# A change to a kernel

A Trainium2 kernel in raw Bass for eight cores. Each change is traced through the code before it is run; then its result is given, and at the end why.

## The inputs

From the reference program:

~~~python
kernel_name = 'mk_conv_seq_d4_conv_nchw16_3e5210'
~~~

The reference program's inputs, by name, type and shape, before any split over the cores:

~~~text
x: float32 [8, 16, 512, 512]
L0_conv_w1: float32 [16, 16, 3, 3]
L0_conv_b1: float32 [16]
L0_conv_w2: float32 [16, 16, 3, 3]
L0_conv_b2: float32 [16]
L1_conv_w1: float32 [16, 16, 3, 3]
L1_conv_b1: float32 [16]
L1_conv_w2: float32 [16, 16, 3, 3]
L1_conv_b2: float32 [16]
L2_conv_w1: float32 [16, 16, 3, 3]
L2_conv_b1: float32 [16]
L2_conv_w2: float32 [16, 16, 3, 3]
L2_conv_b2: float32 [16]
L3_conv_W1: float32 [1, 32]
L3_conv_b1: float32 [32]
L3_conv_W2: float32 [32, 16]
L3_conv_b2: float32 [16]
L3_conv_c: float32 []
L3_conv_L_multiplier: float32 []
L3_conv_init_L: float32 []
~~~

## The kernel

This version passes the check below.

~~~python
from contextlib import ExitStack
import numpy as np
import concourse.bass as bass
from concourse import mybir
ALU = mybir.AluOpType
ACT = mybir.ActivationFunctionType
F32 = mybir.dt.float32
CORES = 8
P = 128
IMAGES, CH, ROWS, COLS = 8, 16, 512, 512
Q = 32
HALF = 64
STEPS = 32
CONVS = 6
HIDDEN = 32
EPS = 1e-6
WIDTH = COLS + 2
PLANE = COLS // 2
TILES = 4
SHARED = (0,)
TURNED = (0, 0, 1, 1, 0, 0, 1)
NEAR = (3, 3, 3, 2, 2, 3)
FAR = (5, 3, 4, 2, 5, 3)
SUMS = 3
PAIR_SUMS = 2
ODD, EVEN = (PLANE + 1, 1, PLANE + 2), (0, PLANE + 1, 1)
LAG = 3.0
X_LAG = 1.3
def order():
    done, ended, jobs, now = [0] * CONVS, {}, [], 0.0
    while len(jobs) < CONVS * STEPS:
        best = None
        for c in range(CONVS):
            k, L = done[c], c + 1
            if k == STEPS or (c and done[c - 1] <= min(k + 1, STEPS - 1)):
                continue
            if L < CONVS and (k >= done[L] + NEAR[L] or k >= done[L] + FAR[L]):
                continue
            if L < CONVS and L % 2 == 0 and k >= done[L + 1] + FAR[L]:
                continue
            if c == 0 and k >= done[1] + FAR[0]:
                continue
            ready = ended[c - 1, min(k + 1, STEPS - 1)] + LAG if c else X_LAG * k
            if best is None or (max(ready, now), -c) < best[:2]:
                best = (max(ready, now), -c, c, k)
        start, _, c, k = best
        now = start + (0.83 if c in SHARED else 1.0) + (0.33 if c == CONVS - 1 else 0.0)
        ended[c, k] = now
        done[c] += 1
        jobs.append((c, k))
    return jobs
JOBS = order()
SHARED_TURNS = {job: n for n, job in enumerate(job for job in JOBS if job[0] in SHARED)}
WARMING = 4
REACH = 256 + 4 * (STEPS - 1) + 2
TABLE = REACH + COLS
SMALL = (("conv_bias", CONVS), ("w1", 1), ("b1", 1), ("out_bias", 1), ("scalars", 3))
LARGE = (("row_index", TILES * STEPS), ("w2", Q), ("distance", TABLE))
def parity(L, f):
    return (f + TURNED[L]) % 2
def seam(c, k, h, f):
    L, t = c + 1, parity(c + 1, f)
    if (h, f // 2) == (0, 0):
        first = 4 * k + 2 * t - 6 + L
        return first == -1 if L % 2 else first in (-2, 0)
    return L == CONVS and (h, f // 2, k, t) == (1, 1, STEPS - 1, 1)
def conv_kernel(nc, x, weights, small, large, out):
    with ExitStack() as ctx:
        def sb(name, shape, dt=F32):
            return ctx.enter_context(nc.sbuf_tensor(name, shape, dt))
        def sem(name):
            return ctx.enter_context(nc.semaphore(name))
        w_sb = [sb(f"w{c}", [P, 5 if c in SHARED else 3, 2, 2, Q]) for c in range(CONVS)]
        small_sb = sb("small_sb", [P, sum(n for _, n in SMALL)])
        large_sb = sb("large_sb", [P, sum(n for _, n in LARGE)])
        parts = {}
        for held, names in ((small_sb, SMALL), (large_sb, LARGE)):
            at = 0
            for name, n in names:
                parts[name] = held[:, at:at + n]
                at += n
        bias_sb, w1, b1, out_bias, scalars = (parts[n] for n, _ in SMALL)
        row_sb, w2, dist_sb = (parts[n] for n, _ in LARGE)
        nears = [sb(f"near{L}", [P, NEAR[L], 2, WIDTH]) for L in range(CONVS)]
        fars = [sb(f"far{L}", [P, FAR[L], 2, WIDTH]) for L in range(CONVS)]
        near_sums = {L: sb(f"near_sums{L}", [P, PAIR_SUMS, 2, PLANE]) for L in SHARED}
        far_sums = {L: sb(f"far_sums{L}", [P, PAIR_SUMS, 2, PLANE]) for L in SHARED}
        shared_sb = sb("shared_sb", [P, 2, 2, PLANE])
        hidden = sb("hidden", [P, TILES, COLS])
        magnitude = sb("magnitude", [P, 4])
        final_bias = sb("final_bias", [P, 1])
        kept = [None] + [nc.dram_tensor(f"kept{L}", (2, Q, 2, WIDTH), F32, kind="Internal").ap() for L in range(1, CONVS)]
        ps = ctx.enter_context(nc.psum_tensor("ps", [P, 8, COLS], F32))
        small_in, large_in = sem("small_in"), sem("large_in")
        weights_in = [sem(f"weights_in{c}") for c in range(CONVS)]
        x_near_in = [sem(f"x_near_in{i}") for i in range(NEAR[0])]
        x_far_in = [sem(f"x_far_in{i}") for i in range(FAR[0])]
        zeros_made, padded = sem("zeros_made"), sem("padded")
        prep_v, prep_a = sem("prep_v"), sem("prep_a")
        final_bias_made = sem("final_bias_made")
        hidden_made, hidden_read = sem("hidden_made"), sem("hidden_read")
        conv_done = [sem(f"conv_done{c}") for c in range(CONVS)]
        near_made = [None] + [sem(f"near_made{L}") for L in range(1, CONVS + 1)]
        far_made = [None] + [sem(f"far_made{L}") for L in range(1, CONVS)]
        next_made = [None] + [sem(f"next_made{L}") for L in range(1, CONVS)]
        last_in = [None] + [sem(f"last_in{L}") for L in range(1, CONVS)]
        weights_made = {c: sem(f"weights_made{c}") for c in SHARED}
        near_sums_made = {c: sem(f"near_sums_made{c}") for c in SHARED}
        far_sums_made = {c: sem(f"far_sums_made{c}") for c in SHARED}
        shared_done, shared_read = sem("shared_done"), sem("shared_read")
        added = {c: sem(f"added{c}") for c in SHARED}
        kept_in = [None] + [sem(f"kept_in{L}") for L in range(1, CONVS)]
        out_stored = [sem(f"out_stored{i}") for i in range(FAR[4])]
        block = ctx.enter_context(nc.Block())
        def half(h):
            return slice(HALF * h, HALF * (h + 1))
        def quad(q):
            return slice(Q * q, Q * (q + 1))
        def near(L, k):
            return nears[L][:, k % NEAR[L], :, :]
        def far(L, k):
            return fars[L][:, k % FAR[L], :, :]
        def sums(j):
            at = 2 * (j % SUMS)
            return ps[:, at:at + 2, :]
        shared = ps[:, 2 * SUMS:2 * SUMS + 2, 0:PLANE]
        @block.sync
        def _(sp):
            def load_near(k):
                sp.dma_start(near(0, k)[:, :, 1:COLS + 1], x[k, 0]).then_inc(x_near_in[k % NEAR[0]], 16)
            def load_far(k):
                sp.dma_start(far(0, k)[:, :, 1:COLS + 1], x[k, 1]).then_inc(x_far_in[k % FAR[0]], 16)
            def keep(L):
                src, dst = near(L, 0), kept[L]
                low, high = quad(TURNED[L]), quad(2 + TURNED[L])
                sp.wait_ge(near_made[L], 1)
                if L % 2 == 0:
                    for i, (q, other) in enumerate(((low, high), (high, low))):
                        sp.dma_start(dst[i, :, 0, :], src[q, 1, :]).then_inc(kept_in[L], 16)
                        sp.dma_start(dst[i, :, 1, :], src[other, 0, :]).then_inc(kept_in[L], 16)
                else:
                    sp.dma_start(dst[0], src[high, :, :]).then_inc(kept_in[L], 16)
                    sp.dma_start(dst[1, :, 0, :], src[low, 1, :]).then_inc(kept_in[L], 16)
                    sp.dma_start(dst[1, :, 1, :], src[low, 0, :]).then_inc(kept_in[L], 16)
            def complete_last(L):
                sp.wait_ge(kept_in[L], 48 if L % 2 else 64)
                sp.wait_ge(far_made[L], STEPS)
                for i, q in enumerate((quad(TURNED[L]), quad(2 + TURNED[L]))):
                    sp.dma_start(far(L, STEPS - 1)[q, :, :], kept[L][i]).then_inc(last_in[L], 16)
            def load_weights(c):
                sp.dma_start(w_sb[c][:, 0:3, :, :, :], weights[:, c]).then_inc(weights_in[c], 16)
            load_near(0)
            load_far(0)
            load_near(1)
            load_far(1)
            load_near(2)
            load_far(2)
            load_weights(1)
            load_far(3)
            sp.wait_ge(padded, 1)
            for c, k in JOBS:
                L = c + 1
                if c == 0 and k + NEAR[0] < STEPS:
                    sp.wait_ge(conv_done[0], k + 1)
                    if 0 in SHARED:
                        sp.wait_ge(near_sums_made[0], k + 1)
                    load_near(k + NEAR[0])
                if c == 0 and k == 0:
                    load_far(4)
                elif c == 0 and k < 3:
                    load_weights(k + 1)
                elif c == 1 and k == 1:
                    sp.dma_start(large_sb[:, :], large).then_inc(large_in, 16)
                elif c == 1 and 2 <= k < 4:
                    load_weights(k + 2)
                if L < CONVS and k == 0:
                    keep(L)
                if L < CONVS and k == STEPS - 1:
                    complete_last(L)
                if c == 1 and k + FAR[0] < STEPS:
                    sp.wait_ge(conv_done[0], k + 1)
                    sp.wait_ge(near_made[2], k + 1)
                    if 0 in SHARED:
                        sp.wait_ge(far_sums_made[0], k + 1)
                    load_far(k + FAR[0])
                if L == CONVS:
                    sp.wait_ge(near_made[L], k + 1)
                    sp.dma_start(out[k], far(4, k)[:, :, 1:COLS + 1]).then_inc(out_stored[k % FAR[4]], 16)
            for i in range(FAR[4]):
                sp.wait_ge(out_stored[i], 16 * ((STEPS - 1 - i) // FAR[4] + 1))
        @block.tensor
        def _(pe):
            def position(k, to):
                pe.wait_ge(hidden_made, k + 1)
                for f in range(TILES):
                    for h in range(2):
                        mm = pe.matmul(to[quad(f), h, :], w2[half(h), :], hidden[half(h), f, :],
                                       start=True, stop=False)
                mm.then_inc(hidden_read, 1)
            def wait_near(c, k):
                if c == 0:
                    pe.wait_ge(x_near_in[k % NEAR[0]], 16 * (k // NEAR[0] + 1))
                else:
                    pe.wait_ge(near_made[c], k + 1)
            def wait_far(c, k):
                if c == 0:
                    pe.wait_ge(x_far_in[k % FAR[0]], 16 * (k // FAR[0] + 1))
                elif k == STEPS - 1:
                    pe.wait_ge(last_in[c], 32)
                else:
                    pe.wait_ge(next_made[c], k + 1)
            def wait_banks(j, c, k):
                if j >= SUMS:
                    before, at = JOBS[j - SUMS]
                    if before in SHARED:
                        pe.wait_ge(added[before], at + 1)
                    else:
                        pe.wait_ge(near_made[before + 1], at + 1)
                        if before % 2 == 0:
                            pe.wait_ge(far_made[before + 1], at + 1)
                if c in SHARED and SHARED_TURNS[c, k] > 0:
                    pe.wait_ge(shared_read, SHARED_TURNS[c, k])
            def columns(c):
                if c not in SHARED:
                    return [(i, ODD[i], 0) for i in range(3)] + [(i, EVEN[i], PLANE) for i in range(3)]
                return [None, (4, ODD[0], 0), (2, ODD[2], 0), (0, EVEN[0], PLANE), (3, EVEN[2], PLANE)]
            def conv(j, c, k):
                to, L = sums(j), c + 1
                if k == 0:
                    pe.wait_ge(weights_in[c], 16)
                    if c in SHARED:
                        pe.wait_ge(weights_made[c], 1)
                wait_banks(j, c, k)
                if L == CONVS:
                    position(k, to)
                steps = columns(c)
                for n, step in enumerate(steps):
                    for t in range(2):
                        if n == 0:
                            (wait_far if t else wait_near)(c, k)
                        if step is None:
                            pe.wait_ge(far_sums_made[c] if t else near_sums_made[c], k + 1)
                            src, first = (far_sums if t else near_sums)[c][:, k % PAIR_SUMS, :, :], 0
                            at, i, start, stop = None, 1, True, True
                        else:
                            i, first, at = step
                            src = far(c, k) if t else near(c, k)
                            start = L < CONVS and (n == 0 or steps[n - 1] is None or steps[n - 1][2] != at)
                            stop = n == len(steps) - 1 or L < CONVS and steps[n + 1][2] != at
                        for f in range(TILES):
                            if parity(L, f) != t:
                                continue
                            for h in range(2):
                                end = 1 if seam(c, k, h, f) else 0
                                tile = shared[quad(f), h, :] if at is None else to[quad(f), h, at:at + PLANE]
                                mm = pe.matmul(tile, w_sb[c][half(h), i, t, end, :],
                                               src[half(h), f // 2, first:first + PLANE], start=start, stop=stop)
                    if step is None:
                        mm.then_inc(shared_done, 1)
                mm.then_inc(conv_done[c], 1)
            pe.wait_ge(zeros_made, 1)
            for _ in range(WARMING):
                for f in range(TILES):
                    for h in range(2):
                        pe.matmul(ps[quad(f), 6 + h, :], hidden[half(h), 0, 0:Q], hidden[half(h), 0, :], start=True, stop=True)
            pe.wait_ge(padded, 1)
            for j, (c, k) in enumerate(JOBS):
                conv(j, c, k)
        @block.gpsimd
        def _(pool):
            def hand_on(L, k):
                pool.wait_ge(far_made[L], k + 1)
                pool.wait_ge(near_made[L], k + 2)
                src = near(L, k + 1)
                for q in (quad(TURNED[L]), quad(2 + TURNED[L])):
                    made = nc.gpsimd.tensor_copy(out=far(L, k)[q, :, 1:COLS + 1], in_=src[q, :, 1:COLS + 1])
                made.then_inc(next_made[L], 1)
            for L in range(CONVS):
                nc.gpsimd.memset(nears[L][:, :, :, 0:WIDTH:WIDTH - 1], 0.0)
                last = nc.gpsimd.memset(fars[L][:, :, :, 0:WIDTH:WIDTH - 1], 0.0)
            last.then_inc(padded, 1)
            pool.wait_ge(padded, 1)
            for c, k in JOBS:
                if c < CONVS - 1 and k > 0:
                    hand_on(c + 1, k - 1)
        @block.scalar
        def _(act):
            def prepare():
                act.wait_ge(prep_v, 5)
                nc.scalar.activation(dist_sb, dist_sb, ACT.Ln, bias=1.0).then_inc(prep_a, 1)
                nc.scalar.activation(row_sb, row_sb, ACT.Ln, bias=1.0).then_inc(prep_a, 1)
            def hidden_rows(k):
                if k == 0:
                    act.wait_ge(prep_v, 8)
                    act.wait_ge(prep_a, 2)
                else:
                    act.wait_ge(hidden_read, k)
                dist, rows = dist_sb.rearrange("p (o n) -> p o n", o=2), hidden.rearrange("p f (o n) -> p f o n", o=2)
                for f in range(TILES):
                    row = 256 * (f // 2) + 4 * k + 2 * parity(CONVS, f)
                    width = PLANE if k == 0 else min(PLANE, (row + P + 2) // 2)
                    at, which = (REACH - row) // 2, f * STEPS + k
                    made = nc.scalar.activation(rows[:, f, :, 0:width], dist[:, :, at:at + width], ACT.Relu,
                                                bias=b1, scale=row_sb[:, which:which + 1])
                made.then_inc(hidden_made, 1)
            def read_shared(c, k):
                n = SHARED_TURNS[c, k]
                act.wait_ge(shared_done, n + 1)
                if n >= 2:
                    before, at = list(SHARED_TURNS)[n - 2]
                    act.wait_ge(added[before], at + 1)
                nc.scalar.activation(shared_sb[:, n % 2, :, :], shared, ACT.Identity,
                                     bias=bias_sb[:, c:c + 1]).then_inc(shared_read, 1)
            def relu_level(j, c, k):
                L = c + 1
                to = near(L, k)[:, :, 1:COLS + 1]
                if c in SHARED:
                    read_shared(c, k)
                    act.wait_ge(added[c], k + 1)
                    nc.scalar.activation(to, to, ACT.Relu).then_inc(near_made[L], 1)
                    act.wait_ge(near_made[L], k + 1)
                else:
                    act.wait_ge(conv_done[c], k + 1)
                    if k >= NEAR[L]:
                        act.wait_ge(conv_done[L], k - NEAR[L] + 1)
                    if k == NEAR[L]:
                        act.wait_ge(kept_in[L], 48)
                    nc.scalar.activation(to, sums(j), ACT.Relu, bias=bias_sb[:, c:c + 1]).then_inc(near_made[L], 1)
                if k >= FAR[L]:
                    act.wait_ge(conv_done[L], k - FAR[L] + 1)
                if c in SHARED:
                    nc.scalar.activation(far(L, k)[:, :, 1:COLS + 1], to, ACT.Copy).then_inc(far_made[L], 1)
                else:
                    nc.scalar.activation(far(L, k)[:, :, 1:COLS + 1], sums(j), ACT.Relu,
                                         bias=bias_sb[:, c:c + 1]).then_inc(far_made[L], 1)
            act.dma_start(w_sb[0][:, 0:3, :, :, :], weights[:, 0]).then_inc(weights_in[0], 16)
            act.dma_start(small_sb[:, :], small).then_inc(small_in, 16)
            act.wait_ge(zeros_made, 1)
            nc.scalar.activation(magnitude[:, 3:4], hidden[:, 0, 0:1], ACT.Ln, bias=1.0)
            act.wait_ge(small_in, 16)
            act.wait_ge(padded, 1)
            for j, (c, k) in enumerate(JOBS):
                if c % 2 == 0:
                    relu_level(j, c, k)
                if c == 2 and k == 0:
                    prepare()
                if c == 4 and k == 0:
                    hidden_rows(0)
                if c == 5 and k + 1 < STEPS:
                    hidden_rows(k + 1)
        @block.vector
        def _(dve):
            def prepare():
                dve.wait_ge(large_in, 16)
                product, abs_c, threshold = magnitude[:, 0:1], magnitude[:, 1:2], magnitude[:, 2:3]
                nc.vector.tensor_tensor(product, scalars[:, 1:2], scalars[:, 2:3], ALU.mult).then_inc(prep_v, 1)
                nc.vector.scalar_tensor_tensor(out=abs_c, in0=scalars[:, 0:1], scalar=-1.0, in1=scalars[:, 0:1],
                                               op0=ALU.mult, op1=ALU.max).then_inc(prep_v, 1)
                dve.wait_ge(prep_v, 2)
                nc.vector.scalar_tensor_tensor(out=threshold, in0=product, scalar=-1.0, in1=product,
                                               op0=ALU.mult, op1=ALU.max).then_inc(prep_v, 1)
                nc.vector.tensor_scalar(dist_sb, dist_sb, abs_c, None, ALU.mult).then_inc(prep_v, 1)
                dve.wait_ge(prep_v, 3)
                nc.vector.tensor_scalar(row_sb, row_sb, threshold, abs_c, ALU.max, ALU.mult).then_inc(prep_v, 1)
            def prepare_rows():
                dve.wait_ge(prep_a, 2)
                nc.vector.tensor_scalar(row_sb, row_sb, EPS, None, ALU.add).then_inc(prep_v, 1)
                dve.wait_ge(prep_v, 6)
                nc.vector.reciprocal(row_sb, row_sb).then_inc(prep_v, 1)
                dve.wait_ge(prep_v, 7)
                nc.vector.tensor_scalar(row_sb, row_sb, w1, None, ALU.mult).then_inc(prep_v, 1)
            def weight_sums(c):
                dve.wait_ge(weights_in[c], 16)
                a_b_c = w_sb[c].rearrange("p i t e n -> p i (t e n)")
                nc.vector.tensor_tensor(a_b_c[:, 3, :], a_b_c[:, 2, :], a_b_c[:, 1, :], ALU.subtract)
                nc.vector.tensor_tensor(a_b_c[:, 4, :], a_b_c[:, 0, :], a_b_c[:, 1, :],
                                        ALU.subtract).then_inc(weights_made[c], 1)
            def pair_sums(src, to):
                return nc.vector.tensor_tensor(to, src[:, :, PLANE + 1:COLS + 1], src[:, :, 1:PLANE + 1], ALU.add)
            def input_sums(k):
                if k >= PAIR_SUMS:
                    dve.wait_ge(conv_done[0], k - PAIR_SUMS + 1)
                dve.wait_ge(x_near_in[k % NEAR[0]], 16 * (k // NEAR[0] + 1))
                pair_sums(near(0, k), near_sums[0][:, k % PAIR_SUMS, :, :]).then_inc(near_sums_made[0], 1)
                dve.wait_ge(x_far_in[k % FAR[0]], 16 * (k // FAR[0] + 1))
                pair_sums(far(0, k), far_sums[0][:, k % PAIR_SUMS, :, :]).then_inc(far_sums_made[0], 1)
            def add_shared(j, c, k):
                L = c + 1
                dve.wait_ge(conv_done[c], k + 1)
                if k >= NEAR[L]:
                    dve.wait_ge(conv_done[L], k - NEAR[L] + 1)
                if k == NEAR[L]:
                    dve.wait_ge(kept_in[L], 48)
                dve.wait_ge(shared_read, SHARED_TURNS[c, k] + 1)
                to, both = near(L, k)[:, :, 1:COLS + 1], shared_sb[:, SHARED_TURNS[c, k] % 2, :, :]
                nc.vector.tensor_tensor(to.rearrange("p s (o n) -> p s o n", o=2),
                                        sums(j).rearrange("p s (o n) -> p s o n", o=2),
                                        both.unsqueeze(2).broadcast_to((P, 2, 2, PLANE)), ALU.add).then_inc(added[c], 1)
            def residual_level(j, c, k):
                L = c + 1
                dve.wait_ge(conv_done[c], k + 1)
                if L == 2:
                    dve.wait_ge(x_far_in[k % FAR[0]], 16 * (k // FAR[0] + 1))
                elif k == STEPS - 1:
                    dve.wait_ge(last_in[L - 2], 32)
                else:
                    dve.wait_ge(next_made[L - 2], k + 1)
                if L < CONVS:
                    if k >= NEAR[L]:
                        dve.wait_ge(conv_done[L], k - NEAR[L] + 1)
                        dve.wait_ge(far_made[L], k - NEAR[L] + 1)
                    if k == NEAR[L]:
                        dve.wait_ge(kept_in[L], 64)
                else:
                    dve.wait_ge(conv_done[4], k + 1)
                old = far(L - 2, k)[:, :, 1:COLS + 1]
                to = old if L == CONVS else near(L, k)[:, :, 1:COLS + 1]
                bias = final_bias[:, 0:1] if L == CONVS else bias_sb[:, c:c + 1]
                nc.vector.scalar_tensor_tensor(out=to, in0=sums(j), scalar=bias, in1=old, op0=ALU.add,
                                               op1=ALU.add).then_inc(near_made[L], 1)
                if L < CONVS:
                    if k >= FAR[L]:
                        dve.wait_ge(conv_done[L], k - FAR[L] + 1)
                        dve.wait_ge(near_made[L + 2], k - FAR[L] + 1)
                        if L == 4:
                            dve.wait_ge(out_stored[k % FAR[4]], 16 * (k // FAR[4]))
                    dve.wait_ge(near_made[L], k + 1)
                    nc.vector.tensor_copy(out=far(L, k)[:, :, 1:COLS + 1], in_=to).then_inc(far_made[L], 1)
            nc.vector.memset(hidden[:, 0, :], 0.0).then_inc(zeros_made, 1)
            for c in SHARED:
                weight_sums(c)
            input_sums(0)
            dve.wait_ge(small_in, 16)
            nc.vector.tensor_tensor(final_bias[:, :], bias_sb[:, 5:6], out_bias, ALU.add).then_inc(final_bias_made, 1)
            dve.wait_ge(padded, 1)
            dve.wait_ge(final_bias_made, 1)
            for j, (c, k) in enumerate(JOBS):
                if c == 0 and k + 1 < STEPS:
                    input_sums(k + 1)
                if c % 2:
                    residual_level(j, c, k)
                elif c in SHARED:
                    add_shared(j, c, k)
                if c == 2 and k == 0:
                    prepare()
                if c == 3 and k == 0:
                    prepare_rows()
def tiles_of(w, c):
    w = np.transpose(w, (2, 3, 1, 0))
    L = c + 1
    pairs = np.zeros((2, 2, CH, 2, 2, 3, 2, CH), w.dtype)
    for shift in range(3):
        for pair, row_in, row_out, dy in ((0, 0, 0, 0), (0, 1, 0, 1), (0, 1, 1, 0),
                                          (1, 0, 0, 2), (1, 0, 1, 1), (1, 1, 1, 2)):
            pairs[pair, row_in, :, :, :, shift, row_out, :] = w[dy, shift][:, None, None, :]
    if L % 2:
        pairs[0, 1, :, :, 1, :, 1, :] = 0
        pairs[1, 0, :, :, 1, :, 0, :] = 0
    else:
        begins = (3 - L // 2) % 2
        pairs[0, 0, :, begins, 1, :, 0, :] = 0
        pairs[1, 1, :, 1 - begins, 1, :, 1, :] = 0
    quads = np.empty_like(pairs)
    for t in range(2):
        for pair in range(2):
            quads[(t + pair + TURNED[c]) % 2, :, :, t] = pairs[pair, :, :, t]
    return np.tile(quads.reshape(HALF, 2, 2, 3, Q).transpose(0, 3, 1, 2, 4), (2, 1, 1, 1, 1))
def kernel(**inputs):
    import concourse.bacc as bacc
    from concourse.bass_utils import run_bass_kernel_spmd
    a = {k: np.asarray(v) for k, v in inputs.items()}
    f32 = np.float32
    columns = np.concatenate([np.arange(1, COLS, 2), np.arange(0, COLS, 2)])
    def tiled(v):
        v = v[:, :, columns]
        def pairs(first):
            return np.roll(v, -first, 1).reshape(CH, 2, 2, STEPS, 2, 2, COLS).transpose(3, 1, 4, 5, 0, 2, 6)
        near = pairs(-6)
        far = np.array(near)
        far[:, :, 0] = pairs(-2)[:, :, 0]
        return np.stack([near.reshape(STEPS, P, 2, COLS), far.reshape(STEPS, P, 2, COLS)], 1)
    convs = [(a[f"L{n}_conv_w{i}"], a[f"L{n}_conv_b{i}"]) for n in range(3) for i in (1, 2)]
    w2 = np.zeros((2, 2, HIDDEN, 2, CH), f32)
    for e in range(2):
        w2[:, e, :, e, :] = a["L3_conv_W2"]
    group = P * np.arange(2)[:, None] + np.arange(2)
    places = np.concatenate([np.arange(1, TABLE, 2), np.arange(0, TABLE, 2)])
    distance = np.maximum(REACH + group.reshape(4, 1) - places, 0)
    f, k = np.arange(TILES)[:, None], np.arange(STEPS)
    rows = (256 * (f // 2) + 4 * k + 2 * parity(CONVS, f)).reshape(1, -1) + group.reshape(4, 1)
    constants = {
        "conv_bias": np.stack([np.tile(b, 8) for _, b in convs], 1),
        "w1": np.tile(a["L3_conv_W1"].reshape(HIDDEN), 4),
        "b1": np.tile(a["L3_conv_b1"], 4),
        "out_bias": np.tile(a["L3_conv_b2"], 8),
        "scalars": np.tile(np.stack([a["L3_conv_c"], a["L3_conv_L_multiplier"], a["L3_conv_init_L"]]), P),
        "row_index": np.repeat(rows.astype(f32), Q, 0),
        "w2": w2,
        "distance": np.repeat(distance.astype(f32), Q, 0),
    }
    shared = {
        "weights": np.stack([tiles_of(w, c) for c, (w, _) in enumerate(convs)], 1),
        "small": np.concatenate([constants[n].reshape(P, -1) for n, _ in SMALL], 1),
        "large": np.concatenate([constants[n].reshape(P, -1) for n, _ in LARGE], 1),
    }
    shared = {name: np.ascontiguousarray(v) for name, v in shared.items()}
    in_maps = [{"x": tiled(a["x"][n]), **shared} for n in range(CORES)]
    nc = bacc.Bacc("TRN2", target_bir_lowering=False, num_devices=1)
    aps = {name: nc.dram_tensor(name, v.shape, mybir.dt.from_np(v.dtype), kind="ExternalInput").ap()
           for name, v in in_maps[0].items()}
    out = nc.dram_tensor("out", (STEPS, P, 2, COLS), F32, kind="ExternalOutput").ap()
    conv_kernel(nc, out=out, **aps)
    results = run_bass_kernel_spmd(nc, in_maps, core_ids=list(range(CORES))).results
    images = [np.asarray(r["out"]).reshape(STEPS, 2, 2, 2, CH, 2, COLS)[:, :, ::-1 if TURNED[CONVS] else 1]
              .transpose(4, 1, 5, 0, 2, 3, 6).reshape(CH, ROWS, COLS)[:, :, np.argsort(columns)] for r in results]
    return np.stack(images)
~~~

## The check

Each version is built for the chip and then run in the instruction-level simulator with its race detector on. The run must end, and the outputs must be finite and agree with the reference within bounds. A version can fail by a data race, a semaphore race, a deadlock, NaN or inf, wrong values, a read of memory that it has not written, or a refusal by the build. The simulator fills memory that was never written with NaN and refuses most reads of bytes that still belong to an earlier tile.

## Change 1, to the kernel above

~~~diff
--- before.py
+++ after.py
@@ -17,7 +17,7 @@
 WIDTH = COLS + 2
 PLANE = COLS // 2
 TILES = 4
-SHARED = (0,)
+SHARED = (0, 2, 4)
 TURNED = (0, 0, 1, 1, 0, 0, 1)
 NEAR = (3, 3, 3, 2, 2, 3)
 FAR = (5, 3, 4, 2, 5, 3)
@@ -279,10 +279,26 @@
                 nc.gpsimd.memset(nears[L][:, :, :, 0:WIDTH:WIDTH - 1], 0.0)
                 last = nc.gpsimd.memset(fars[L][:, :, :, 0:WIDTH:WIDTH - 1], 0.0)
             last.then_inc(padded, 1)
+            def far_pair_sums(L, k):
+                if k < STEPS - 1:
+                    pool.wait_ge(next_made[L], k + 1)
+                else:
+                    pool.wait_ge(last_in[L], 32)
+                if k >= PAIR_SUMS:
+                    pool.wait_ge(conv_done[L], k - PAIR_SUMS + 1)
+                src = far(L, k)
+                nc.gpsimd.tensor_tensor(far_sums[L][:, k % PAIR_SUMS, :, :], src[:, :, PLANE + 1:COLS + 1],
+                                        src[:, :, 1:PLANE + 1], ALU.add).then_inc(far_sums_made[L], 1)
+                pool.wait_ge(far_sums_made[L], k + 1)
             pool.wait_ge(padded, 1)
             for c, k in JOBS:
-                if c < CONVS - 1 and k > 0:
-                    hand_on(c + 1, k - 1)
+                L = c + 1
+                if L < CONVS and k > 0:
+                    hand_on(L, k - 1)
+                    if L in SHARED:
+                        far_pair_sums(L, k - 1)
+                if L in SHARED and k == STEPS - 1:
+                    far_pair_sums(L, k)
         @block.scalar
         def _(act):
             def prepare():
@@ -426,9 +442,12 @@
                             dve.wait_ge(out_stored[k % FAR[4]], 16 * (k // FAR[4]))
                     dve.wait_ge(near_made[L], k + 1)
                     nc.vector.tensor_copy(out=far(L, k)[:, :, 1:COLS + 1], in_=to).then_inc(far_made[L], 1)
+                    if L in SHARED:
+                        if k >= PAIR_SUMS:
+                            dve.wait_ge(conv_done[L], k - PAIR_SUMS + 1)
+                        pair_sums(near(L, k), near_sums[L][:, k % PAIR_SUMS, :, :]).then_inc(near_sums_made[L], 1)
             nc.vector.memset(hidden[:, 0, :], 0.0).then_inc(zeros_made, 1)
-            for c in SHARED:
-                weight_sums(c)
+            weight_sums(0)
             input_sums(0)
             dve.wait_ge(small_in, 16)
             nc.vector.tensor_tensor(final_bias[:, :], bias_sb[:, 5:6], out_bias, ALU.add).then_inc(final_bias_made, 1)
@@ -445,6 +464,8 @@
                     prepare()
                 if c == 3 and k == 0:
                     prepare_rows()
+                if k == 0 and c + 1 in SHARED:
+                    weight_sums(c + 1)
 def tiles_of(w, c):
     w = np.transpose(w, (2, 3, 1, 0))
     L = c + 1
~~~

### Trace

1. The diff, hunk by hunk.
- `SHARED = (0, 2, 4)`: changes `order()` costs (0.83 for c = 2, 4), widens `w_sb[2]` and `w_sb[4]` to five taps, adds `near_sums`/`far_sums` for 2 and 4 and their semaphores, and moves convs 2 and 4 to the shared PSUM path.
- Pool: `far_pair_sums(L, k)` reads `far(L, k)`, writes `far_sums[L]`, increments `far_sums_made[L]`, and waits on `next_made`, `last_in` and `conv_done`.
- Pool loop: calls it after `hand_on`, and once more at k = 31.
- DVE `residual_level`: for L in 2, 4 adds `pair_sums` into `near_sums[L]`, behind `conv_done[L] >= k - 1`.
- DVE prologue: only `weight_sums(0)`.
- DVE loop: `weight_sums(c + 1)` at the end of jobs (1,0) and (3,0).

2. Is there SBUF space? Weights 3·2560 + 3·1536 = 12288; small 48; large 1054·4 = 4216; nears 16·4112 = 65792; fars 22·4112 = 90464; sums 6·4096 = 24576; `shared_sb` 4096; hidden 8192; magnitude and final bias 20. The total is 209692 bytes, against the roughly 208 KiB = 212992 that the Trainium skill's SBUF page gives as usable. About 3300 bytes remain, enough for small alignment pads. Semaphores number 74, below the 256 on the core, of which some are reserved.

3. Are the weight sums ready? `load_weights(2)` is issued on SP at job (0,1), and `load_weights(4)` at (1,2). `weight_sums(2)` waits `weights_in[2] >= 16` and increments `weights_made[2]`; PE waits for it at k = 0. The index is c + 1 = 2 or 4, as conv 2 or 4 wants. This closes.

4. Are the far sums correctly fed? Trip k = 0: at job (1,1) Pool runs `hand_on(2, 0)`, then waits `next_made[2] >= 1` and adds odd and even planes of the completed tile. At k = 31 the wait is `last_in[2] >= 32`, the two DMAs of `complete_last`. This fp32 `tensor_tensor` add with SBUF operands on Pool is legal. Slot reuse at k >= 2 waits `conv_done[L] >= k - 1`, whose conv read slot k - 2. The data side closes.

5. Are the near sums correctly fed? `near_made[L] >= k + 1` is waited before `tensor_copy`, so `pair_sums` reads a finished tile. The later overwrite of `near(L, k)` waits `conv_done[L] >= k + 1`, and that conv waited `near_sums_made[L] >= k + 1`. No race here.

6. Can the new DVE wait block in job order? In `residual_level` at job (1, k), `dve.wait_ge(conv_done[L], k - PAIR_SUMS + 1)` wants conv (2, k-2) done. `order()` admits (1, k) once k < done[2] + 3, so it guarantees only done[2] >= k - 2, that is conv (2, k-3). The wait can name a job that is later in JOBS. The order has to be worked out.

7. Run `order()` with LAG 3, cost 0.83 for c = 0, 2, 4.
- idx0 (0,0) 0–0.83; idx1 (0,1) 1.3–2.13; idx2 (0,2) 2.6–3.43. (0,3) is held by done[1] + 3.
- idx3 (1,0) 5.13–6.13; idx4 (0,3) 6.13–6.96; idx5 (1,1) 6.96–7.96; idx6 (0,4) 7.96–8.79.
- idx7 (1,2) 9.96–10.96; idx8 (2,0), ready 10.96, wins the tie by larger c, 10.96–11.79.
- At 11.79: (1,3) has ready 8.79 + 3 = 11.79, and (0,5) can start too. Guards for (1,3): 3 >= done[2] + 3 = 4 is false, and 3 >= done[3] + 4 = 4 is false, so it is eligible.

8. Does rounding break those ties? In units of 2^-53: end of (1,1) is 71697306067738296. Ready of (2,0) and the end of (1,2) both round to 98718903831961280, an exact tie that goes to (2,0). Ready of (1,3) is 106194879213396288, and now is 106194879213396304. Ready is not above now, so (1,3) ties with (0,5) at `now` and wins through `-c`.

9. Continue. idx9 (1,3) 11.79–12.79. (2,1) is ready at 10.96 + 3 = 13.96. (1,4) is held by done[2] + 3 = 4. idx10 (0,5) 12.79–13.62. (0,6) passes 6 < done[1] + 3 = 7 and starts at 13.62, before 13.96: idx11 (0,6) 13.62–14.45. idx12 is (2,1). These margins are far above rounding.

10. Follow the engines. At idx7 DVE waits `conv_done[2] >= 1`, supplied by idx8. PE can run idx8: its banks are those of idx5, `near_sums_made[2]` is at least 1, and Pool has made far sum 0 at (1,1). That one closes.
At idx9, k = 3, DVE finishes near and far of level 2, then waits `conv_done[2] >= 2`, supplied only by (2,1) at idx12.
PE runs idx10 (0,5): it needs `near_sums_made[0] >= 6`, from `input_sums(5)`, issued by DVE at idx6. It proceeds.
PE then reaches idx11 (0,6). Its first step is `None`, with `pe.wait_ge(near_sums_made[0], 7)`. The seventh increment comes from `input_sums(6)`, which DVE issues at job (0,5), idx10, behind its wait in idx9.

11. Does anything else release it? `near_sums_made[0]` is incremented only in `input_sums`, on DVE. `conv_done[2]` is incremented only by PE at the end of conv 2, and PE's stream has idx11 before idx12. PE waits for DVE and DVE waits for PE, with no timing involved.

12. Remaining places. For L = 4, NEAR[4] = 2 guarantees done[4] >= k - 1 before (3, k), so the same DVE wait names only earlier jobs. Pool's wait for tile k - 1 at (L-1, k) needs done[L] >= k - 2, which the order guarantees. Shared PSUM banks 6 and 7 and `shared_sb` remain ordered by `shared_read` and `added`.

13. Weighing: space, operands and data ordering close. The cycle at (1,3), (0,5), (0,6), (2,1) follows from fixed program order and is met on every schedule, early in the run. The forecast is a deadlock.

Verdict before the run: it deadlocks (chance of passing: 3 in 100).

### Result

The version deadlocked.

~~~text
DeadlockException: Deadlock detected!
simulate(): machine quiescent with 25 timeline(s) still parked — deadlock:
  Core 0: PE waits for DVE, DVE waits for PE.
  Core 0: PE is stuck at I-940 (Matmult, kernel.py:256): near_sums_made0 (Sem153) is 6 and must be >= 7. DVE I-11932 (TensorTensor, kernel.py:395) would add 1, but comes 2 instructions after I-11929, where DVE is stuck; 25 more instructions would add to it.
  Core 0: DVE is stuck at I-11929 (TensorTensor, kernel.py:395): conv_done2 (Sem125) is 1 and must be >= 2. PE I-1027 (Matmult, kernel.py:256) would add 
~~~

## Trying a fix

Steps 6 to 11 found it: PE lacks `near_sums_made0` 7, DVE `conv_done2` 2; the text is cut there. `order()` must guarantee `done[2] >= k - 1` before `(1, k)`. One admission rule also covers Pool's `far_pair_sums(2, 31)`, which needs `conv_done[2] >= 30`, missed by step 12.

~~~diff
--- before.py
+++ after.py
@@ -38,4 +38,6 @@
                 continue
             if L < CONVS and L % 2 == 0 and k >= done[L + 1] + FAR[L]:
+                continue
+            if L in SHARED and k >= done[L] + PAIR_SUMS:
                 continue
             if c == 0 and k >= done[1] + FAR[0]:
~~~

With the rule, `(2, 1)` precedes `(1, 3)`, and both sum-slot waits name earlier jobs. `order()` stays live: `(2, k - 2)` needs only `done[1] >= k`, and `NEAR[4]` already implies the rule for level 4. No buffer or semaphore is added. The remaining risk is a race or value error in the newly shared levels 3 and 5, hidden so far by the early stop; their waits match level 1's, so a pass is likely. Chance of passing: 88 in 100.

The patched version passed the check.

The pass confirms that admitting `(1, k)` only when `done[2] >= k - 1` cures the deadlock; the patched version was not run on a chip. It gives up conv 1's third tile of lead over conv 2. A third near-sum slot for level 2 would also bring DVE's wait within `done[2] >= k - 2`; it would leave Pool's call at k = 31 as it is. The forecast's "needs only `done[1] >= k`" is false: with `NEAR[3] = 2`, `(2, k - 2)` also needs `done[3] >= k - 3`.

## Why change 1 failed

In a fixed job order no deadlock arises when every wait on another engine's count is supplied by an earlier job, or by the same job without a cycle among the waits inside it. A count from a later job can still arrive, as at idx7 in step 10, if nothing on the way to it needs work behind the wait. Before the change, level 2 had no sum slots to reuse, and its waits stayed within the `NEAR` and `FAR` bounds of `order()`.

DVE's wait for `conv_done[2]` and PE's wait for `near_sums_made[0]` are both in the kernel's own code, and each engine meets its waits in program order, so a chip would hang too; the Trainium skill's page on debugging hangs names an unsatisfiable set of semaphore waits as a cause.

The trace in hindsight. Steps 6, 10 and 11 decided it and hold. The result confirms the two stuck values, and so the part of the computed order that step 8's tie supported. Step 12's bound for level 4 also holds, so the patched version's rule adds nothing there. Its bound for Pool covers tile k - 1 but leaves out the extra call at k = 31, where Pool asks for one conv more than `NEAR[2] = 3` guarantees; the failing run stopped long before that call.

To carry over. When a new buffer has fewer slots than the one whose depth bounds a fixed job order, check whether the count its reuse wait asks for comes from a job earlier in that order. Where it comes from a later job, follow both engines' streams up to it: there is a deadlock if the supplier first needs something that lies behind the wait. Check an extra call at the last tile separately.
